# A change to a kernel

A Trainium2 kernel in raw Bass. Each change is traced through the code before it is run; then its result is given, and at the end why.

## The inputs

From the reference program:

~~~python
kernel_name = 'mk_adaln_ffn_d1_seqx_r2_032373'
_drawn_inputs = setup_inputs
def setup_inputs(seed: int=0):
    np.random.seed(seed)
    _w = jnp.asarray
    def _rec_inputs():
        import jax
        import jax.numpy as jnp
        _rk = jax.random.key(seed)
        x = -0.000125 + 0.9999 * jax.random.normal(jax.random.fold_in(_rk, 1), (2, 2048, 512), jnp.float32)
        _lenS = 2048 - jax.random.randint(jax.random.fold_in(_rk, 7), (2,), 0, max(1, 2048 // 4) + 1, jnp.int32)
        _lenS2 = 2048 - jax.random.randint(jax.random.fold_in(_rk, 8), (2,), 0, max(1, 2048 // 4) + 1, jnp.int32)
        cond_1024 = jax.random.uniform(jax.random.fold_in(_rk, 11), (2, 512), jnp.float32, 0.0, 0.999927)
        return (x, cond_1024)
    x, cond_1024 = _rec_inputs()
    def _L0_cond_setup():
        import jax, jax.numpy as jnp
        import numpy as np
        DT = 0.001
        key = jax.random.key(seed)
        k1, k2 = jax.random.split(key)
        inputs = jax.random.normal(k1, (16, 1024, 512), dtype=jnp.float32)
        initial_state = jax.random.uniform(k2, (16, 512), dtype=jnp.float32)
        return {'inputs': inputs, 'initial_state': initial_state}
    _L0_cond_all = _L0_cond_setup()
    _L0_cond_in = {k: v for k, v in _L0_cond_all.items() if k in ()}
    del _L0_cond_all
    def _L0_ffn_setup():
        import jax, jax.numpy as jnp
        import numpy as np
        B, S, D = (4, 1024, 512)
        N_EXPERTS, EXPERT_SIZE = (16, 128)
        WIDTH = N_EXPERTS * EXPERT_SIZE
        key = jax.random.key(seed)
        k_x, k_w1, k_w2, k_g = jax.random.split(key, 4)
        x = jax.random.normal(k_x, (B, S, D), dtype=jnp.float32)
        w1 = jax.random.normal(k_w1, (D, WIDTH), dtype=jnp.float32) / np.sqrt(D).astype(np.float32)
        b1 = jnp.zeros((WIDTH,), dtype=jnp.float32)
        w2 = jax.random.normal(k_w2, (WIDTH, D), dtype=jnp.float32) / np.sqrt(WIDTH).astype(np.float32)
        b2 = jnp.zeros((D,), dtype=jnp.float32)
        return {'x': x, 'w1': w1, 'b1': b1, 'w2': w2, 'b2': b2}
    _L0_ffn_all = _L0_ffn_setup()
    _L0_ffn_in = {k: v for k, v in _L0_ffn_all.items() if k in ('w1', 'b1', 'w2', 'b2')}
    del _L0_ffn_all
    return {'x': x, 'cond_1024': cond_1024, 'L0_ffn_w1': _L0_ffn_in['w1'], 'L0_ffn_b1': _L0_ffn_in['b1'], 'L0_ffn_w2': _L0_ffn_in['w2'], 'L0_ffn_b2': _L0_ffn_in['b2']}
def setup_inputs(seed=0):
    import zlib
    import numpy as np
    out = dict(_drawn_inputs(seed))
    spreads = {'L0_ffn_b1': (0.0, 0.8), 'L0_ffn_b2': (0.0, 0.8)}
    factors = {}
    for name, (base, spread) in spreads.items():
        noise = np.random.default_rng([zlib.crc32(name.encode()), seed]).standard_normal(out[name].shape)
        drawn = base * np.exp(spread * noise) if base else spread * noise
        out[name] = jnp.asarray(drawn.astype(out[name].dtype))
    for name, factor in factors.items():
        out[name] = (out[name] * factor).astype(out[name].dtype)
    return out
~~~

## The kernel

This version passes the check below. Parts that the changes do not touch are left out, as marked.

~~~python
from contextlib import ExitStack
import numpy as np
import concourse.bass as bass
from concourse import mybir
ALU = mybir.AluOpType
ACT = mybir.ActivationFunctionType
AXIS = mybir.AxisListType
F32 = mybir.dt.float32
BF16 = mybir.dt.bfloat16
I32 = mybir.dt.int32
P = 128
DT = 0.001
PER_DT = float(np.float32(1.0 / float(np.float32(DT))))
def spike_ffn(nc, x, x_turned, cond, cond_cols, w1, w_pairs, b1_cols, b2, out):
    B, S, D = x.shape
    F = w1.shape[1]
    BLK = S // P
    DC = D // P
    FC = F // P
    NE = B * DC
    ROWS = B * S
    XQ = 4
    TQ = BLK // XQ
    XH = 8
    TH = BLK // XH
    WQ = 4
    STRIP = 32
    STRIPS = P // STRIP
    BY_HAND = 8
    WARM = 8
    FAR = 4.0 * ROWS
    NEVER = 1.0e30
    assert BLK == 16 and D == 512 and B == 2 and F == 2048
    x_blk = x.rearrange("b (p t) d -> b p t d", t=BLK)
    out_blk = out.rearrange("b (p t) d -> b p t d", t=BLK)
    out_rows = out.rearrange("b s d -> (b s) d")
    x_rows = x.rearrange("b s d -> (b s) d")
    x_sixteen = x_turned.rearrange("b d (k t) -> (b d k) t", t=BLK)
    def piece(q):
        return slice(q * TQ, (q + 1) * TQ)
    with ExitStack() as ctx:
        def sb(name, shape, dt=F32):
            return ctx.enter_context(nc.sbuf_tensor(name, shape, dt))
        def sem(name):
            return ctx.enter_context(nc.semaphore(name))
        def psum(name):
            return ctx.enter_context(nc.psum_tensor(name, [P, 512], F32))
        x_sb = [sb(f"x_sb{b}", [P, BLK, D]) for b in range(B)]
        w_sb = sb("w_sb", [P, FC, 2, D])
        w1_sb = sb("w1_sb", [P, DC, F])
        total_two = [sb(f"total_two{b}", [P, TH, D]) for b in range(B)]
        total = [sb(f"total{b}", [P, D]) for b in range(B)]
        block_sum = sb("block_sum", [P, B, DC, P + 1])
        under = [sb(f"under{b}", [P, DC, P]) for b in range(B)]
        idle_part = sb("idle_part", [P, D])
        idle_base = sb("idle_base", [P, D])
        idle_row = sb("idle_row", [P, D])
        b2_row = sb("b2_row", [P, D])
        block_hot = [sb(f"block_hot{b}", [P, DC, P], BF16) for b in range(B)]
        block_hot_t = [sb(f"block_hot_t{b}", [P, DC, P], BF16) for b in range(B)]
        token_under = sb("token_under", [P, NE, BLK + 1], BF16)
        token_hot = sb("token_hot", [P, NE, BLK], BF16)
        many = sb("many", [P, BLK])
        many_run = [sb(f"many_run{b}", [P, BLK], BF16) for b in range(B)]
        grid = [sb(f"grid{b}", [P, 2 * BLK], BF16) for b in range(B)]
        member_run = [sb(f"member_run{b}", [P, DC], BF16) for b in range(B)]
        place_hot = [sb(f"place_hot{b}", [P, DC, P], BF16) for b in range(B)]
        facts_high = sb("facts_high", [P, NE, 3], BF16)
        facts_low = sb("facts_low", [P, NE, 3], BF16)
        w1_at = [sb(f"w1_at{b}", [P, 1], I32) for b in range(B)]
        place_fact = [sb(f"place_fact{b}", [P, 2]) for b in range(B)]
        place_slot = [sb(f"place_slot{b}", [P, P]) for b in range(B)]
        spk_t = sb("spk_t", [P, DC, P])
        ident = sb("ident", [P, P])
        ident_b = sb("ident_b", [P, P], BF16)
        ones_b = sb("ones_b", [P, P], BF16)
        upper_b = sb("upper_b", [P, P], BF16)
        up_to = sb("up_to", [P, P])
        ones = sb("ones", [P, P])
        token_keep = sb("token_keep", [P, DC * BLK], BF16)
        b1_col = sb("b1_col", [P, FC])
        relu_b1 = sb("relu_b1", [P, FC])
        minus_relu_b1 = sb("minus_relu_b1", [P, FC])
        start_c = sb("start_c", [P, NE])
        goal = sb("goal", [P, 2, NE])
# ... lines 86 to 129 left out
        w2_sb = w_sb[:, :, 1, :]
        hidden = [w_sb[:, m // 4, 0, m % 4 * P:(m % 4 + 1) * P] for m in range(FC)]
        table_row = [w_sb[:, 4 + c, 0, :] for c in range(DC)]
        new_row = w_sb[:, 8, 0, :]
        again = x_sb[0]
        own_x = again[:, 0, :]
        own_run = again[:, 1, :]
# ... lines 137 to 172 left out
        ps_checks = ps_table[DC - 1]
        x_in = [[sem(f"x_in{b}_{h}") for h in range(XH)] for b in range(B)]
        w_in = [sem(f"w_in{m}") for m in range(FC)]
        w2_first_in = sem("w2_first_in")
        w1_in = sem("w1_in")
        w1_got = [sem(f"w1_got{b}") for b in range(B)]
        start_in = sem("start_in")
        b1_in = sem("b1_in")
        b2_in = sem("b2_in")
        const_ready = sem("const_ready")
        ones_ready = sem("ones_ready")
        pool_step = sem("pool_step")
        dve_step = sem("dve_step")
        act_step = sem("act_step")
        scaled_ready = sem("scaled_ready")
        b1_ready = sem("b1_ready")
        relu_b1_ready = sem("relu_b1_ready")
        first_columns_ready = sem("first_columns_ready")
        table_hidden_ready = sem("table_hidden_ready")
        table_summed = sem("table_summed")
        table_rows_ready = sem("table_rows_ready")
        totals_ready = sem("totals_ready")
        totals_summed = sem("totals_summed")
        blocks_compared = sem("blocks_compared")
        sums_ready = sem("sums_ready")
        idle_part_cleared = sem("idle_part_cleared")
        b2_first_in = sem("b2_first_in")
        idle_part_ready = sem("idle_part_ready")
        sixteen_listed = sem("sixteen_listed")
        sixteen_got = [sem(f"sixteen_got{b}") for b in range(B)]
        token_ready = sem("token_ready")
        blocks_picked = sem("blocks_picked")
        blocks_turned = sem("blocks_turned")
        blocks_copied = sem("blocks_copied")
        tokens_counted = sem("tokens_counted")
        general_run = sem("general_run")
        general_before = sem("general_before")
        general_numbered = sem("general_numbered")
        given_back = sem("given_back")
        members_counted = sem("members_counted")
        members_before = sem("members_before")
        places_ready = sem("places_ready")
        places_summed = sem("places_summed")
        places_listed = sem("places_listed")
        slots_placed = sem("slots_placed")
        rows_summed = sem("rows_summed")
        rows_copied = sem("rows_copied")
        singles_listed = sem("singles_listed")
        general_listed = sem("general_listed")
        general_got = sem("general_got")
        odd_ready = sem("odd_ready")
        checks_summed = sem("checks_summed")
        redo_ready = sem("redo_ready")
        strip_first_ready = sem("strip_first_ready")
        strips_summed = sem("strips_summed")
        strips_copied = sem("strips_copied")
        idle_summed = sem("idle_summed")
        idle_copied = sem("idle_copied")
        idle_added = [[sem(f"idle_added{b}_{q}") for q in range(XQ)] for b in range(B)]
        idle_stored = [sem(f"idle_stored{b}") for b in range(B)]
        hidden_summed = sem("hidden_summed")
        hidden_ready = sem("hidden_ready")
        out_summed = sem("out_summed")
        row_ready = sem("row_ready")
        singles_scattered = sem("singles_scattered")
        general_scattered = sem("general_scattered")
        again_init_in = sem("again_init_in")
        again_turned = sem("again_turned")
        again_at_ready = sem("again_at_ready")
        again_got = sem("again_got")
        again_spk_ready = sem("again_spk_ready")
        again_spk_turned = sem("again_spk_turned")
        again_spk_copied = sem("again_spk_copied")
        again_hidden_summed = sem("again_hidden_summed")
        again_hidden_ready = sem("again_hidden_ready")
        again_out_summed = sem("again_out_summed")
        again_row_ready = sem("again_row_ready")
        again_scattered = sem("again_scattered")
        passed = sem("passed")
        loop_step = sem("loop_step")
        def over(ap, n):
            return ap.rearrange("p (t o) -> p t o", o=1).to_broadcast([P, ap.shape[1], n])
        def along(ap, m):
            return ap.rearrange("p (o k) -> p o k", o=1).to_broadcast([P, m, ap.shape[1]])
        def own(b):
            return slice(b * DC, (b + 1) * DC)
        def redo_count(eng):
            return eng.value_load(redo_i[0:1, 0:1], min_val=1, max_val=BLK + 1)
        block = ctx.enter_context(nc.Block())
        @block.sync
        def _(sp):
            def load_pair(m):
                sp.dma_start(w_sb[:, m, :, :], w_pairs[m * P:(m + 1) * P, :, :]).then_inc(w_in[m], 16)
            def load_x(h):
                b, half = h // XH, h % XH
                tokens = slice(half * TH, (half + 1) * TH)
                sp.dma_start(x_sb[b][:, tokens, :], x_blk[b, :, tokens, :]).then_inc(x_in[b][half], 16)
            sp.dma_start(w_sb[:, 0, 0, :], w_pairs[0:P, 0, :]).then_inc(w_in[0], 16)
            sp.dma_start(w_sb[:, 0, 1, :], w_pairs[0:P, 1, :]).then_inc(w2_first_in, 16)
            load_pair(1)
            sp.dma_start(start_c[:, :], cond_cols).then_inc(start_in, 16)
            load_x(0)
            load_pair(2)
            load_x(1)
            for m in range(3, 8):
                load_pair(m)
                load_x(2 * m - 4)
                if m < 7:
                    load_x(2 * m - 3)
            load_pair(8)
            load_x(11)
            load_x(12)
            load_pair(9)
            load_x(13)
            load_pair(10)
            load_x(14)
            load_x(15)
            for m in range(11, FC):
                load_pair(m)
            sp.dma_start(b2_row[:, :], b2.rearrange("(o d) -> o d", o=1).to_broadcast([P, D])).then_inc(b2_in, 16)
            def store_idle(b, q):
                sp.wait_ge(idle_added[b][q], 1)
                sp.dma_start(out_blk[b, :, piece(q), :], x_sb[b][:, piece(q), :]).then_inc(idle_stored[b], 16)
            for b, q in ((0, 0), (0, 2), (0, 3), (0, 1), (1, 0), (1, 1), (1, 2), (1, 3)):
                store_idle(b, q)
            for b in range(B):
                sp.wait_ge(idle_stored[b], 16 * XQ)
            sp.wait_ge(singles_scattered, 16 * NE)
            sp.wait_ge(general_scattered, 16)
        @block.gpsimd
        def _(pool):
            steps = [0]
            def chain(ins):
                steps[0] += 1
                ins.then_inc(pool_step, 1)
                pool.wait_ge(pool_step, steps[0])
            chain(pool.memset(ones[:, :], 1.0))
            pool.sem_inc(ones_ready, 1)
            chain(pool.memset(ident[:, :], 0.0))
            chain(pool.memset(ident_b[:, :], 0.0))
            chain(pool.memset(ones_b[:, :], 1.0))
            pool.iota(part_i[:, :], pattern=[[1, 1]], base=0, channel_multiplier=1).then_inc(const_ready, 1)
            pool.iota(name_i[:, :], pattern=[[1, P + 1]], base=0, channel_multiplier=0).then_inc(const_ready, 1)
            pool.iota(sixteen_i[:, :], pattern=[[P * P, NE]], base=0, channel_multiplier=P).then_inc(const_ready, 1)
            pool.affine_select(out=up_to[:, :], in_=ones[:, :], compare_op=ALU.is_ge, fill=0.0, base=0,
                               pattern=[[1, P]], channel_multiplier=-1).then_inc(const_ready, 1)
            pool.wait_ge(first_columns_ready, 1)
            pool.affine_select(out=ident[:, :], in_=ident[:, :], compare_op=ALU.not_equal, fill=1.0, base=0,
                               pattern=[[-1, P]], channel_multiplier=1).then_inc(const_ready, 1)
            pool.affine_select(out=ident_b[:, :], in_=ident_b[:, :], compare_op=ALU.not_equal, fill=1.0, base=0,
                               pattern=[[-1, P]], channel_multiplier=1).then_inc(const_ready, 1)
            pool.affine_select(out=upper_b[:, :], in_=ones_b[:, :], compare_op=ALU.is_gt, fill=0.0, base=0,
                               pattern=[[1, P]], channel_multiplier=-1).then_inc(const_ready, 1)
            last_row = pool.to_reg(ROWS - 1)
            def get_sixteens(b):
                pool.wait_ge(sixteen_listed, b + 1)
                for c in range(DC):
                    col = b * DC + c
                    pool.indirect_dma_start(out=rates[:, col, :], out_offset=None, in_=x_sixteen,
                                            in_offset=bass.IndirectOffsetOnAxis(ap=sixteen_at[:, col:col + 1], axis=0)
                                            ).then_inc(sixteen_got[b], 16)
            def get_w1(b):
                pool.wait_ge(places_listed, b + 1)
                pool.indirect_dma_start(out=w1_got_rows[b], out_offset=None, in_=w1,
                                        in_offset=bass.IndirectOffsetOnAxis(ap=w1_at[b][:, :], axis=0)
                                        ).then_inc(w1_got[b], 16)
            def add_row(to, row):
                pool.indirect_dma_start(out=out_rows, out_offset=bass.IndirectOffsetOnAxis(ap=to, axis=0),
                                        in_=row, in_offset=None, bounds_check=last_row, oob_is_err=False,
                                        compute_op=ALU.add).then_inc(singles_scattered, 16)
            def add_idle(b, begin, end):
                for t in range(begin, end):
                    chain(pool.tensor_tensor(x_sb[b][:, t, :], x_sb[b][:, t, :], idle_row[:, :], ALU.add))
                    if t % TQ == TQ - 1:
                        pool.sem_inc(idle_added[b][t // TQ], 1)
            get_sixteens(0)
            get_sixteens(1)
            get_w1(0)
            pool.wait_ge(idle_copied, 1)
            add_idle(0, 0, 5)
            get_w1(1)
            add_idle(0, 5, 8)
            pool.wait_ge(singles_listed, 1)
            for b in range(B):
                if b == 1:
                    pool.wait_ge(general_listed, 1)
                    pool.indirect_dma_start(out=general_x[:, :], out_offset=None, in_=x_rows,
                                            in_offset=bass.IndirectOffsetOnAxis(ap=from_general[:, :], axis=0)
                                            ).then_inc(general_got, 16)
                pool.wait_ge(idle_stored[b], 16 * XQ)
                for c in range(DC):
                    col = b * DC + c
                    pool.wait_ge(table_rows_ready, c + 1)
                    add_row(to_single[:, col:col + 1], table_row[c])
            pool.wait_ge(redo_ready, 1)
            redo = redo_count(pool)
            pool.wait_ge(row_ready, 1)
            pool.indirect_dma_start(out=out_rows, out_offset=bass.IndirectOffsetOnAxis(ap=to_general[:, :], axis=0),
                                    in_=new_row, in_offset=None, bounds_check=last_row, oob_is_err=False
                                    ).then_inc(general_scattered, 16)
            with pool.If(redo > 1):
                pool.wait_ge(singles_scattered, 16 * NE)
                pool.wait_ge(general_scattered, 16)
                pool.dma_start(w1_sb[:, :, :], w1.rearrange("(c p) f -> p c f", p=P)).then_inc(w1_in, 16)
                pool.dma_start(own_init, cond.rearrange("(o b) d -> o b d", o=1).to_broadcast([P, B, D])).then_inc(
                    again_init_in, 16)
                for b in range(B):
                    with pool.Fori(1, redo) as tile:
                        pool.wait_ge(again_at_ready, tile + b * BLK)
                        pool.sem_inc(passed, 1)
                        pool.indirect_dma_start(out=own_x, out_offset=None, in_=x_rows,
                                                in_offset=bass.IndirectOffsetOnAxis(ap=own_at_i[:, :], axis=0)
                                                ).then_inc(again_got, 16)
                        pool.wait_ge(again_row_ready, tile + b * BLK)
                        pool.sem_inc(passed, 1)
                        pool.indirect_dma_start(out=out_rows,
                                                out_offset=bass.IndirectOffsetOnAxis(ap=own_at_i[:, :], axis=0),
                                                in_=own_row, in_offset=None, bounds_check=last_row,
                                                oob_is_err=False).then_inc(again_scattered, 16)
                        pool.wait_ge(again_scattered, tile * 16 + b * BLK * 16)
                        pool.sem_inc(passed, 1)
                    pool.sem_inc(passed, 1)
                pool.sem_inc(passed, 1)
        @block.scalar
        def _(act):
            steps = [0]
            def chain(ins):
                steps[0] += 1
                ins.then_inc(act_step, 1)
                act.wait_ge(act_step, steps[0])
            act.dma_start(b1_col[:, :], b1_cols).then_inc(b1_in, 16)
            def table_chunk(m, part):
                act.wait_ge(w_in[m], 16)
                weights = table_hidden[:, m, part]
                chain(act.activation(weights, weights, ACT.Relu, bias=b1_col[:, m:m + 1], scale=PER_DT))
                act.activation(weights, weights, ACT.Identity, bias=minus_relu_b1[:, m:m + 1]).then_inc(table_hidden_ready, 1)
            def copy_blocks(b):
                act.wait_ge(blocks_turned, b + 1)
                act.activation(block_hot_t[b][:, :, :], ps_small[:, :].rearrange("p (c k) -> p c k", c=DC),
                               ACT.Copy).then_inc(blocks_copied, 1)
            def copy_sums(b):
                act.wait_ge(blocks_compared, b + 1)
                act.activation(block_sum[:, b, :, 1:P + 1], ps_turn[:, :].rearrange("p (c k) -> p c k", c=DC),
                               ACT.Copy).then_inc(sums_ready, 1)
            act.wait_ge(idle_part_cleared, 1)
# ... lines 418 to 423 left out
            for half in range(2):
                table_chunk(1, slice(half * 2 * P, (half + 1) * 2 * P))
            for m in range(2, FC):
                table_chunk(m, slice(0, D))
                if m == 6:
# ... lines 429 to 433 left out
                if m == 13:
# ... lines 435 to 437 left out
                    act.wait_ge(idle_summed, 1)
                    act.activation(idle_row[:, :], ps_idle[:, :], ACT.Copy).then_inc(idle_copied, 1)
            def relu_hidden(m, summed, count, ready):
                act.wait_ge(summed, count)
                act.activation(hidden[m], ps_hidden[m % 2][:, 0:P], ACT.Relu,
                               bias=b1_col[:, m:m + 1], scale=PER_DT).then_inc(ready, 1)
            act.wait_ge(table_summed, FC)
            act.activation(table_row[0], ps_table[0][:, :], ACT.Copy).then_inc(table_rows_ready, 1)
            for m in range(FC):
                relu_hidden(m, hidden_summed, m + 1, hidden_ready)
                if 1 <= m < DC:
# ... lines 449 to 451 left out
            with act.If(redo > 1):
                for b in range(B):
                    with act.Fori(1, redo) as tile:
                        act.wait_ge(again_spk_turned, tile + b * BLK)
                        act.activation(spk_t[:, :, :], ps_small[:, :].rearrange("p (c k) -> p c k", c=DC),
                                       ACT.Copy).then_inc(again_spk_copied, 1)
                        for m in range(FC):
                            relu_hidden(m, again_hidden_summed, tile * FC + (b * BLK * FC - FC + m + 1),
                                        again_hidden_ready)
                    act.sem_inc(passed, 1)
# ... lines 462 to 464 left out
        def _(dve):
            steps = [0]
            def chain(ins):
                steps[0] += 1
                ins.then_inc(dve_step, 1)
                dve.wait_ge(dve_step, steps[0])
# ... lines 471 to 484 left out
            def first_columns():
                dve.wait_ge(b1_in, 16)
                dve.tensor_scalar(minus_relu_b1[:, :], b1_col[:, :], -1.0, 0.0, ALU.mult, ALU.min).then_inc(b1_ready, 1)
                dve.wait_ge(w_in[0], 16)
                weights = table_hidden[:, 0, 0:P]
                chain(dve.tensor_scalar(weights, weights, PER_DT, b1_col[:, 0:1], ALU.mult, ALU.add))
                dve.wait_ge(b1_ready, 1)
                dve.tensor_scalar(weights, weights, 0.0, minus_relu_b1[:, 0:1], ALU.max, ALU.add).then_inc(
                    first_columns_ready, 1)
            def idle_by_hand(m):
                if m == 0:
                    dve.wait_ge(relu_b1_ready, 1)
                    dve.wait_ge(b2_first_in, 16)
                dve.wait_ge(w_in[m] if m > 0 else w2_first_in, 16)
                step = dve.scalar_tensor_tensor(out=idle_part[:, :], in0=w2_sb[:, m, :], scalar=relu_b1[:, m:m + 1],
                                                in1=idle_part[:, :], op0=ALU.mult, op1=ALU.add)
                if m < BY_HAND - 1:
                    chain(step)
                else:
                    step.then_inc(idle_part_ready, 1)
            def rise_levels():
                dve.wait_ge(start_in, 16)
                chain(dve.tensor_copy(start_t[:, :, :], along(start_c[:, :], 2)))
                chain(dve.tensor_tensor(below[:, :, :], start_t[:, :, :], goal[:, :, :], ALU.subtract))
                chain(dve.tensor_tensor(below[:, :, :], below[:, :, :], half_ulp[:, :, :], ALU.add))
# ... lines 510 to 520 left out
            def names():
                dve.wait_ge(const_ready, 3)
                chain(dve.tensor_copy(name_f[:, :], name_i[:, :]))
                chain(dve.tensor_copy(facts_low[:, :, 0:1].rearrange("p e o -> p (e o)"), part_i[:, :].to_broadcast([P, NE])))
                chain(dve.tensor_copy(sixteen_f[:, :], sixteen_i[:, :]))
                chain(dve.tensor_scalar(strip_i[:, :], part_i[:, :], STRIP - 1, None, ALU.bitwise_and))
                dve.tensor_scalar(strip_first[:, :], strip_i[:, :], 0.0, None, ALU.is_equal).then_inc(strip_first_ready, 1)
            def block_totals(b, begin, end):
                for h in range(begin, end):
                    dve.wait_ge(x_in[b][h], 16)
                    tokens = x_sb[b][:, h * TH:(h + 1) * TH, :]
                    if h == 0:
                        chain(dve.tensor_scalar(total_two[b][:, :, :], tokens, 0.0, None, ALU.max))
                    else:
                        chain(dve.scalar_tensor_tensor(out=total_two[b][:, :, :], in0=tokens, scalar=0.0,
                                                       in1=total_two[b][:, :, :], op0=ALU.max, op1=ALU.add))
# ... lines 537 to 539 left out
            def find_blocks(b):
                mine = own(b)
                dve.wait_ge(totals_summed, b + 1)
                chain(dve.tensor_tensor(under[b][:, :, :], ps_turn[:, :].rearrange("p (c k) -> p c k", c=DC),
                                        over(theta_sum[:, 0, mine], P), ALU.is_lt))
                dve.sem_inc(blocks_compared, 1)
                chain(dve.tensor_reduce(blocks_under[:, mine], under[b][:, :, :], AXIS.X, ALU.add))
                dve.scalar_tensor_tensor(out=sixteen_at[:, mine], in0=blocks_under[:, mine], scalar=float(P - 1),
                                         in1=sixteen_f[:, mine], op0=ALU.min, op1=ALU.add).then_inc(sixteen_listed, 1)
            def find_sums(b):
                mine = own(b)
                dve.wait_ge(sums_ready, b + 1)
                chain(dve.scalar_tensor_tensor(out=under[b][:, :, :], in0=under[b][:, :, :], scalar=DT,
                                               in1=block_sum[:, b, :, 1:P + 1], op0=ALU.mult, op1=ALU.mult))
                chain(dve.tensor_reduce(sum_at[:, mine], under[b][:, :, :], AXIS.X, ALU.max))
            def pick_blocks(b):
                dve.tensor_tensor(block_hot[b][:, :, :], over(blocks_under[:, own(b)], P), along(block_name, DC),
                                  ALU.is_equal).then_inc(blocks_picked, 1)
                chain(dve.tensor_scalar(facts_high[:, own(b), 2:3].rearrange("p e o -> p (e o)"), blocks_under[:, own(b)],
                                        float(BLK), float(b * S), ALU.mult, ALU.add))
            def find_tokens(b):
                mine = own(b)
                if b == B - 1:
                    dve.wait_ge(blocks_copied, B)
                dve.wait_ge(sixteen_got[b], 16 * DC)
                chain(dve.tensor_scalar(rate_home[b], rates[:, mine, :], 0.0, DT, ALU.max, ALU.mult))
                chain(dve.tensor_tensor_scan(climb_home[b].rearrange("p e t -> p (e t)"), token_keep[:, :],
                                             rate_home[b].rearrange("p e t -> p (e t)"), 0.0, ALU.mult, ALU.add))
                chain(dve.tensor_tensor(climb_home[b], climb_home[b], over(sum_at[:, mine], BLK), ALU.add))
                chain(dve.tensor_tensor(token_under[:, mine, 1:BLK], climb_home[b][:, :, 0:BLK - 1],
                                        over(theta[:, 0, mine], BLK - 1), ALU.is_lt))
                if b == 0:
                    chain(dve.tensor_tensor(token_hot[:, mine, :], token_under[:, mine, 0:BLK],
                                            token_under[:, mine, 1:BLK + 1], ALU.subtract))
                else:
                    chain(dve.tensor_tensor(under_home[b], climb_home[b][:, :, 0:BLK - 1], over(theta[:, 0, mine], BLK - 1),
                                            ALU.is_lt))
                    chain(dve.tensor_scalar(token_hot[:, mine, 0:1], under_home[b][:, :, 0:1], -1.0, 1.0, ALU.mult, ALU.add))
                    chain(dve.tensor_tensor(token_hot[:, mine, 1:BLK], under_home[b], token_under[:, mine, 2:BLK + 1],
                                            ALU.subtract))
                dve.sem_inc(token_ready, 1)
            def find_general(b):
                dve.wait_ge(tokens_counted, b + 1)
                chain(dve.tensor_scalar(many_home[b], ps_counts[b], 1.5, None, ALU.is_gt))
                chain(dve.tensor_tensor_scan(many_run[b][:, :], ones[:, 0:BLK], many_home[b], 0.0, ALU.mult, ALU.add))
                chain(dve.tensor_copy(grid[b][:, BLK:2 * BLK], ps_counts[b]))
                dve.sem_inc(general_run, 1)
            def number_general(b):
                dve.wait_ge(general_before, b + 1)
                chain(dve.scalar_tensor_tensor(out=grid[b][:, 0:BLK], in0=many_run[b][:, :], scalar=ps_before[b],
                                               in1=many_home[b], op0=ALU.add, op1=ALU.mult))
                dve.sem_inc(general_numbered, 1)
            def find_slots(b):
                mine = own(b)
                dve.wait_ge(given_back, b + 1)
                chain(dve.tensor_tensor(slot_home[b], ps_back[:, mine, 0:BLK], token_hot[:, mine, :], ALU.mult))
                with nc.allow_low_precision(reason="whole numbers that the type holds"):
                    chain(dve.tensor_reduce(facts_high[:, mine, 1:2].rearrange("p e o -> p (e o)"), slot_home[b],
                                            AXIS.X, ALU.add))
            def count_members(b):
                mine = own(b)
                chain(dve.tensor_scalar(member_home[b], facts_high[:, mine, 1:2].rearrange("p e o -> p (e o)"), 0.5, None,
                                        ALU.is_gt))
                chain(dve.tensor_tensor_scan(member_run[b][:, :], ones[:, 0:DC], member_home[b], 0.0, ALU.mult, ALU.add))
                dve.sem_inc(members_counted, 1)
                with nc.allow_low_precision(reason="whole numbers that the type holds"):
                    chain(dve.tensor_reduce(facts_low[:, mine, 2:3].rearrange("p e o -> p (e o)"),
                                            token_under[:, mine, 1:BLK], AXIS.X, ALU.add))
            def place_members(b):
                mine = own(b)
                dve.wait_ge(members_before, b + 1)
                chain(dve.scalar_tensor_tensor(out=place_home[b], in0=member_run[b][:, :], scalar=ps_members[b],
                                               in1=member_home[b], op0=ALU.add, op1=ALU.mult))
                chain(dve.tensor_tensor(place_hot[b][:, :, :], over(place_home[b], P), along(slot_name, DC), ALU.is_equal))
                dve.sem_inc(places_ready, 1)
            def list_places(b):
                dve.wait_ge(places_summed, b + 1)
                dve.tensor_copy(w1_at[b][:, :], ps_places[b][:, 0:1]).then_inc(places_listed, 1)
                dve.tensor_copy(place_fact[b][:, 1:2], ps_places[b][:, 2:3])
                dve.tensor_scalar(place_slot[b][:, :], slot_name, ps_places[b][:, 1:2], None, ALU.is_equal).then_inc(
                    slots_placed, 1)
            def list_singles():
                chain(dve.tensor_tensor(count_part[:, :, :], ps_back[:, :, BLK:2 * BLK], token_hot[:, :, :], ALU.mult))
                chain(dve.tensor_reduce(met[:, :], count_part[:, :, :], AXIS.X, ALU.add))
                chain(dve.tensor_tensor(row_at[:, :], facts_high[:, :, 2:3].rearrange("p e o -> p (e o)"),
                                        facts_low[:, :, 2:3].rearrange("p e o -> p (e o)"), ALU.add))
                chain(dve.tensor_scalar(not_single[:, :], met[:, :], 1.0, FAR, ALU.not_equal, ALU.mult))
                dve.tensor_tensor(to_single[:, :], row_at[:, :], not_single[:, :], ALU.add).then_inc(singles_listed, 1)
            def find_odd():
                dve.tensor_tensor(over_two[:, :].rearrange("p (b c) -> p b c", b=B), block_sum[:, :, :, P],
                                  theta_sum[:, 1, :].rearrange("p (b c) -> p b c", b=B), ALU.is_ge)
                chain(dve.tensor_scalar(under_zero[:, :], start_c[:, :], 0.0, float(2 * P), ALU.is_lt, ALU.mult))
                chain(dve.scalar_tensor_tensor(out=over_two[:, :], in0=over_two[:, :], scalar=float(2 * P), in1=under_zero[:, :],
                                               op0=ALU.mult, op1=ALU.add))
                chain(dve.tensor_reduce(checks[:, 3:4], over_two[:, :], AXIS.X, ALU.add))
            def count_crowd():
                chain(dve.tensor_tensor(checks[:, 0:1], many_run[0][:, BLK - 1:BLK], many_run[1][:, BLK - 1:BLK], ALU.add))
                for b in range(B):
                    chain(dve.tensor_copy(checks[:, b + 1:b + 2], member_run[b][:, DC - 1:DC]))
                dve.sem_inc(odd_ready, 1)
            def copy_rows():
                dve.wait_ge(rows_summed, 1)
                chain(dve.tensor_copy(slot_sums[:, :], ps_rows))
                dve.sem_inc(rows_copied, 1)
            def list_general():
                chain(dve.tensor_scalar(slot_count[:, :], slot_sums[:, 0:1], 1.0, None, ALU.max))
                chain(dve.reciprocal(slot_count[:, :], slot_count[:, :]))
                chain(dve.tensor_scalar(slot_row[:, :], slot_sums[:, 1:2], slot_count[:, 0:1], None, ALU.mult))
                chain(dve.tensor_scalar(none_far[:, :], slot_sums[:, 0:1], 0.5, FAR, ALU.is_lt, ALU.mult))
                dve.tensor_copy(from_general[:, :], slot_row[:, :])
                dve.tensor_tensor(to_general[:, :], slot_row[:, :], none_far[:, :], ALU.add).then_inc(general_listed, 1)
            def judge():
                dve.wait_ge(checks_summed, 1)
                chain(dve.tensor_scalar(crowd[:, :], ps_checks[:, 0:4], P + 0.5, float(BLK), ALU.is_gt, ALU.mult))
                chain(dve.tensor_reduce(redo_f[:, :], crowd[:, :], AXIS.X, ALU.max))
                dve.tensor_scalar(redo_i[:, :], redo_f[:, :], 1.0, None, ALU.add).then_inc(redo_ready, 1)
            def add_idle(b, begin, end):
                dve.wait_ge(idle_copied, 1)
                tokens = x_sb[b][:, begin:end, :]
                last = dve.tensor_tensor(tokens, tokens, along(ps_idle[:, :], end - begin), ALU.add)
                if end % TQ == 0:
                    last.then_inc(idle_added[b][end // TQ - 1], 1)
                else:
                    chain(last)
            first_columns()
            idle_by_hand(0)
            idle_by_hand(1)
            rise_levels()
            names()
            block_totals(0, 0, 2)
            idle_by_hand(2)
            block_totals(0, 2, 4)
            idle_by_hand(3)
            block_totals(0, 4, 6)
            idle_by_hand(4)
            block_totals(0, 6, XH)
            idle_by_hand(5)
            block_totals(1, 0, 1)
            find_blocks(0)
            pick_blocks(0)
            idle_by_hand(6)
            block_totals(1, 1, 3)
            idle_by_hand(7)
            block_totals(1, 3, 5)
            find_sums(0)
            block_totals(1, 5, 6)
            block_totals(1, 6, XH)
            find_tokens(0)
            find_blocks(1)
            find_general(0)
            pick_blocks(1)
            number_general(0)
            find_sums(1)
            find_slots(0)
            count_members(0)
            find_odd()
            place_members(0)
            list_places(0)
            find_tokens(1)
            add_idle(0, 8, 9)
            find_general(1)
            number_general(1)
            add_idle(0, 9, 10)
            find_slots(1)
            count_members(1)
            place_members(1)
            list_places(1)
            add_idle(0, 10, 12)
            add_idle(0, 12, 16)
            copy_rows()
            list_singles()
            list_general()
            for q in range(XQ):
                add_idle(1, q * TQ, (q + 1) * TQ)
            count_crowd()
            judge()
            dve.wait_ge(general_got, 16)
            dve.wait_ge(b2_in, 16)
            chain(dve.tensor_tensor(general_x[:, :], general_x[:, :], b2_row[:, :], ALU.add))
            dve.wait_ge(out_summed, 1)
            dve.tensor_tensor(new_row, ps_out[:, :], general_x[:, :], ALU.add).then_inc(row_ready, 1)
            def loop_chain(ins):
                ins.then_inc(loop_step, 1)
                dve.wait_ge(loop_step, 1)
                dve.sem_clear(loop_step)
            def round_down(to, sums):
                loop_chain(dve.tensor_copy(own_near, sums))
                loop_chain(dve.tensor_tensor(to, own_near, sums, ALU.is_gt))
                loop_chain(dve.tensor_tensor(to, own_near, to, ALU.subtract))
            def again_spikes(b, tile):
                dve.sem_inc(again_at_ready, 1)
                dve.wait_ge(again_got, tile * 16 + b * BLK * 16)
                loop_chain(dve.tensor_scalar(own_rate, own_x, 0.0, DT, ALU.max, ALU.mult))
                loop_chain(dve.tensor_tensor(own_run, own_run, own_rate, ALU.add))
                loop_chain(dve.tensor_tensor(own_rate, own_run, own_before, ALU.add))
                loop_chain(dve.tensor_tensor(own_rate, own_rate, own_init[:, b, :], ALU.add))
                round_down(own_floor, own_rate)
                loop_chain(dve.tensor_tensor(own_floor, own_floor, end_floor, ALU.min))
                loop_chain(dve.tensor_tensor(own_rate, end_floor, own_floor, ALU.subtract))
                loop_chain(dve.scalar_tensor_tensor(out=own_floor, in0=own_rate, scalar=is_last[:, 0:1], in1=own_floor,
                                                    op0=ALU.mult, op1=ALU.add))
                loop_chain(dve.tensor_tensor(own_spk, own_floor, old_floor, ALU.subtract))
                dve.sem_inc(again_spk_ready, 1)
                loop_chain(dve.tensor_copy(old_floor, own_floor))
                loop_chain(dve.tensor_scalar(own_token[:, :], own_token[:, :], 1.0, None, ALU.add))
                loop_chain(dve.tensor_scalar(is_last[:, :], own_token[:, :], BLK - 1.0, None, ALU.is_equal))
                dve.wait_ge(again_out_summed, tile + b * BLK)
                loop_chain(dve.tensor_tensor(own_row, ps_out[:, :], b2_row[:, :], ALU.add))
                loop_chain(dve.tensor_tensor(own_row, own_row, own_x, ALU.add))
                dve.sem_inc(again_row_ready, 1)
                dve.wait_ge(again_scattered, tile * 16 + b * BLK * 16)
                loop_chain(dve.tensor_scalar(own_at[:, :], own_at[:, :], 1.0, None, ALU.add))
                loop_chain(dve.tensor_copy(own_at_i[:, :], own_at[:, :]))
            dve.wait_ge(redo_ready, 1)
            redo = redo_count(dve)
            for b in range(B):
                dve.wait_ge(idle_stored[b], 16 * XQ)
            with dve.If(redo > 1):
                dve.wait_ge(again_init_in, 16)
                for b in range(B):
                    dve.wait_ge(again_turned, b + 1)
                    loop_chain(dve.tensor_scalar(own_before, ps_turn[:, :], DT, None, ALU.mult))
                    loop_chain(dve.tensor_scalar(own_after, ps_met[:, :], DT, None, ALU.mult))
                    loop_chain(dve.tensor_tensor(own_rate, own_before, own_init[:, b, :], ALU.add))
                    round_down(old_floor, own_rate)
                    loop_chain(dve.tensor_tensor(own_rate, own_after, own_init[:, b, :], ALU.add))
                    round_down(end_floor, own_rate)
                    loop_chain(dve.memset(own_run, 0.0))
                    loop_chain(dve.memset(own_token[:, :], 0.0))
                    loop_chain(dve.memset(is_last[:, :], 0.0))
                    loop_chain(dve.tensor_scalar(own_at[:, :], part_i[:, :], float(BLK), float(b * S), ALU.mult, ALU.add))
                    loop_chain(dve.tensor_copy(own_at_i[:, :], own_at[:, :]))
                    with dve.Fori(1, redo) as tile:
                        again_spikes(b, tile)
                    dve.sem_inc(passed, 1)
                dve.sem_inc(passed, 1)
            dve.sem_inc(passed, 1)
        @block.tensor
        def _(pe):
            def parts_ready(m, end):
                if m == 0:
                    return end - 1
                return DC - 1 + (end + 1) // 2 if m == 1 else DC + m
            def table_part(m, begin, end):
                if m == 0 and end == 1:
                    pe.wait_ge(first_columns_ready, 1)
                else:
                    pe.wait_ge(table_hidden_ready, parts_ready(m, end))
                if m == 0:
                    pe.wait_ge(w2_first_in, 16)
                for c in range(begin, end):
                    last = pe.matmul(ps_table[c][:, :], table_hidden[:, m, c * P:(c + 1) * P], w2_sb[:, m, :],
                                     start=(m == 0), stop=(m == FC - 1))
                if end == DC:
                    last.then_inc(table_summed, 1)
            def table_chunk(m):
                table_part(m, 0, DC)
            def add_strips(begin, end):
                pe.wait_ge(relu_b1_ready, 1)
                for k in range(begin, end):
                    m = BY_HAND + k
                    strip = slice(k % STRIPS * STRIP, (k % STRIPS + 1) * STRIP)
                    if m < FC:
                        pe.wait_ge(w_in[m], 16)
                        pe.matmul(ps_idle[strip, :], relu_b1[:, m:m + 1].to_broadcast([P, STRIP]), w2_sb[:, m, :],
                                  start=(k < STRIPS), stop=(m > FC - STRIPS))
                    else:
                        pe.wait_ge(idle_part_ready, 1)
                        pe.matmul(ps_idle[strip, :], ones[:, 0:STRIP], idle_part[:, :],
                                  start=False, stop=True).then_inc(strips_summed, 1)
            def join_strips():
                pe.wait_ge(strips_copied, 1)
                pe.wait_ge(strip_first_ready, 1)
                pe.matmul(ps_idle[:, :], strip_first[:, 0:1].to_broadcast([P, P]), idle_base[:, :],
                          start=True, stop=True).then_inc(idle_summed, 1)
            def sum_totals(b):
                pe.wait_ge(totals_ready, b + 1)
                if b > 0:
                    pe.wait_ge(sums_ready, b)
                else:
                    pe.wait_ge(const_ready, 4)
                for c in range(DC):
# ... lines 822 to 824 left out
            def turn_blocks(b):
                pe.wait_ge(blocks_picked, b + 1)
                if b == 0:
                    pe.wait_ge(const_ready, 6)
                else:
                    pe.wait_ge(blocks_copied, b)
                for c in range(DC):
                    last = pe.matmul(ps_small[:, c * P:(c + 1) * P], block_hot[b][:, c, :], ident_b[:, :], start=True, stop=True)
                last.then_inc(blocks_turned, 1)
            def count_tokens(b):
                pe.wait_ge(token_ready, b + 1)
                for c in range(DC):
                    last = pe.matmul(ps_counts[b], block_hot[b][:, c, :], token_hot[:, b * DC + c, :],
                                     start=(c == 0), stop=(c == DC - 1))
                last.then_inc(tokens_counted, 1)
            def count_before(b):
                pe.wait_ge(general_run, b + 1)
                pe.wait_ge(const_ready, 7)
                last = pe.matmul(ps_before[b], upper_b[:, :], many_run[b][:, BLK - 1:BLK], start=True, stop=(b == 0))
                if b > 0:
                    last = pe.matmul(ps_before[b], ones_b[:, :], many_run[0][:, BLK - 1:BLK], start=False, stop=True)
                last.then_inc(general_before, 1)
            def give_back(b):
                pe.wait_ge(general_numbered, b + 1)
                pe.wait_ge(blocks_copied, b + 1)
                for c in range(DC):
                    last = pe.matmul(ps_back[:, b * DC + c, :], block_hot_t[b][:, c, :], grid[b][:, :], start=True, stop=True)
                last.then_inc(given_back, 1)
            def count_members(b):
                pe.wait_ge(members_counted, b + 1)
                pe.wait_ge(sums_ready, B)
                pe.matmul(ps_members[b], upper_b[:, :], member_run[b][:, DC - 1:DC], start=True, stop=True).then_inc(
                    members_before, 1)
            def sum_places(b):
                pe.wait_ge(places_ready, b + 1)
                for facts in (facts_high, facts_low):
                    for c in range(DC):
                        last = pe.matmul(ps_places[b], place_hot[b][:, c, :], facts[:, b * DC + c, :],
                                         start=(facts is facts_high and c == 0), stop=(facts is facts_low and c == DC - 1))
                last.then_inc(places_summed, 1)
            def sum_rows():
                pe.wait_ge(slots_placed, B)
                for b in range(B):
                    last = pe.matmul(ps_rows, place_slot[b][:, :], place_fact[b][:, :], start=(b == 0), stop=(b == B - 1))
                last.then_inc(rows_summed, 1)
            def general_first(m):
                if m >= 2:
                    pe.wait_ge(hidden_ready, m - 1)
                for b in range(B):
                    last = pe.matmul(ps_hidden[m % 2][:, 0:P], w1_got_rows[b][:, m * P:(m + 1) * P], place_slot[b][:, :],
                                     start=(b == 0), stop=(b == B - 1))
                last.then_inc(hidden_summed, 1)
            def general_second(m):
                if m == 0:
                    pe.wait_ge(table_rows_ready, 1)
                pe.wait_ge(hidden_ready, m + 1)
                last = pe.matmul(ps_out[:, :], hidden[m], w2_sb[:, m, :], start=(m == 0), stop=(m == FC - 1))
                if m == FC - 1:
                    last.then_inc(out_summed, 1)
            def sum_checks():
                pe.wait_ge(odd_ready, 1)
                pe.wait_ge(table_rows_ready, DC)
                pe.matmul(ps_checks[:, 0:4], ones[:, :], checks[:, :], start=True, stop=True).then_inc(checks_summed, 1)
            def first_layer(ready, base):
                for m in range(FC):
                    if m >= 2:
                        pe.wait_ge(ready, base + m - 1)
                    for c in range(DC):
                        last = pe.matmul(ps_hidden[m % 2][:, 0:P], w1_sb[:, c, m * P:(m + 1) * P],
                                         spk_t[:, c, :], start=(c == 0), stop=(c == DC - 1))
                    yield last
            def second_layer(ready, base):
                for m in range(FC):
                    pe.wait_ge(ready, base + m + 1)
                    last = pe.matmul(ps_out[:, :], hidden[m], w2_sb[:, m, :], start=(m == 0), stop=(m == FC - 1))
                return last
            pe.wait_ge(ones_ready, 1)
# ... lines 902 to 920 left out
            count_before(0)
            add_strips(STRIPS, FC - BY_HAND + 1)
            give_back(0)
            turn_blocks(1)
# ... lines 925 to 949 left out
            general_first(1)
            for m in range(FC):
                general_second(m)
                if m + 2 < FC:
                    general_first(m + 2)
                if m == 10:
# ... lines 956 to 958 left out
            with pe.If(redo > 1):
                pe.wait_ge(row_ready, 1)
                pe.wait_ge(w1_in, 16)
                for b in range(B):
# ... lines 963 to 967 left out
                    with pe.Fori(1, redo) as tile:
# ... lines 969 to 972 left out
                        pe.wait_ge(again_spk_copied, tile + b * BLK)
                        base = tile * FC + (b * BLK * FC - FC)
                        for last in first_layer(again_hidden_ready, base):
                            last.then_inc(again_hidden_summed, 1)
# ... lines 977 to 980 left out
def kernel(**inputs):
# ... lines 982 to 986 left out
    B, S, D = x.shape
# ... lines 988 to 998 left out
    for name, value in layouts.items():
        a = np.ascontiguousarray(value)
        arrays[f"in_{name}"] = a
        args.append(nc.dram_tensor(f"in_{name}", a.shape, mybir.dt.from_np(a.dtype), kind="ExternalInput").ap())
    out = nc.dram_tensor("out", (B, S, D), mybir.dt.float32, kind="ExternalOutput").ap()
# ... lines 1004 to 1007 left out
~~~

## The check

Each version is built for the chip and then run in the instruction-level simulator with its race detector on. The run must end, and the outputs must be finite and agree with the reference within bounds. A version can fail by a data race, a semaphore race, a deadlock, NaN or inf, wrong values, a read of memory that it has not written, or a refusal by the build. The simulator fills memory that was never written with NaN and refuses most reads of bytes that still belong to an earlier tile.

## Change 1, to the kernel above

~~~diff
--- before.py
+++ after.py
@@ -26,6 +26,7 @@
     WQ = 4
     STRIP = 32
     STRIPS = P // STRIP
+    RAW = (1, 2)
     BY_HAND = 8
     WARM = 8
     FAR = 4.0 * ROWS
@@ -228,6 +229,8 @@
         strips_copied = sem("strips_copied")
         idle_summed = sem("idle_summed")
         idle_copied = sem("idle_copied")
+        raw_stored = sem("raw_stored")
+        raw_added = sem("raw_added")
         idle_added = [[sem(f"idle_added{b}_{q}") for q in range(XQ)] for b in range(B)]
         idle_stored = [sem(f"idle_stored{b}") for b in range(B)]
         hidden_summed = sem("hidden_summed")
@@ -293,10 +296,16 @@
             def store_idle(b, q):
                 sp.wait_ge(idle_added[b][q], 1)
                 sp.dma_start(out_blk[b, :, piece(q), :], x_sb[b][:, piece(q), :]).then_inc(idle_stored[b], 16)
-            for b, q in ((0, 0), (0, 2), (0, 3), (0, 1), (1, 0), (1, 1), (1, 2), (1, 3)):
+            sp.wait_ge(w_in[FC - 1], 16)
+            for q in RAW:
+                for h in range(q * TQ // TH, (q + 1) * TQ // TH):
+                    sp.wait_ge(x_in[0][h], 16)
+                sp.dma_start(out_blk[0, :, piece(q), :], x_sb[0][:, piece(q), :]).then_inc(raw_stored, 16)
+            for b, q in ((0, 0), (0, 3), (1, 0), (1, 1), (1, 2), (1, 3)):
                 store_idle(b, q)
             for b in range(B):
-                sp.wait_ge(idle_stored[b], 16 * XQ)
+                sp.wait_ge(idle_stored[b], 16 * (XQ if b else XQ - len(RAW)))
+            sp.wait_ge(raw_added, 16 * len(RAW))
             sp.wait_ge(singles_scattered, 16 * NE)
             sp.wait_ge(general_scattered, 16)
         @block.gpsimd
@@ -347,11 +356,14 @@
                         pool.sem_inc(idle_added[b][t // TQ], 1)
             get_sixteens(0)
             get_sixteens(1)
+            pool.wait_ge(idle_copied, 1)
+            pool.wait_ge(raw_stored, 16 * len(RAW))
+            for q in RAW:
+                pool.dma_start(out_blk[0, :, piece(q), :], along(idle_row[:, :], TQ), accum_op=ALU.add
+                               ).then_inc(raw_added, 16)
             get_w1(0)
-            pool.wait_ge(idle_copied, 1)
-            add_idle(0, 0, 5)
+            add_idle(0, 0, TQ)
             get_w1(1)
-            add_idle(0, 5, 8)
             pool.wait_ge(singles_listed, 1)
             for b in range(B):
                 if b == 1:
@@ -359,7 +371,8 @@
                     pool.indirect_dma_start(out=general_x[:, :], out_offset=None, in_=x_rows,
                                             in_offset=bass.IndirectOffsetOnAxis(ap=from_general[:, :], axis=0)
                                             ).then_inc(general_got, 16)
-                pool.wait_ge(idle_stored[b], 16 * XQ)
+                pool.wait_ge(idle_stored[b], 16 * (XQ if b else XQ - len(RAW)))
+                pool.wait_ge(raw_added, 16 * len(RAW))
                 for c in range(DC):
                     col = b * DC + c
                     pool.wait_ge(table_rows_ready, c + 1)
@@ -696,16 +709,15 @@
             place_members(0)
             list_places(0)
             find_tokens(1)
-            add_idle(0, 8, 9)
+            add_idle(0, 12, 13)
             find_general(1)
             number_general(1)
-            add_idle(0, 9, 10)
+            add_idle(0, 13, 14)
             find_slots(1)
             count_members(1)
             place_members(1)
             list_places(1)
-            add_idle(0, 10, 12)
-            add_idle(0, 12, 16)
+            add_idle(0, 14, 16)
             copy_rows()
             list_singles()
             list_general()
@@ -753,7 +765,8 @@
             dve.wait_ge(redo_ready, 1)
             redo = redo_count(dve)
             for b in range(B):
-                dve.wait_ge(idle_stored[b], 16 * XQ)
+                dve.wait_ge(idle_stored[b], 16 * (XQ if b else XQ - len(RAW)))
+                dve.wait_ge(raw_added, 16 * len(RAW))
             with dve.If(redo > 1):
                 dve.wait_ge(again_init_in, 16)
                 for b in range(B):
~~~

### Trace

1. The hunks in order.
 - `RAW = (1, 2)` is a new constant.
 - Semaphores `raw_stored` and `raw_added` are new.
 - sync: waits `w_in[15]`, then `x_in[0][h]` for q=1,2, stores raw `x_sb[0]` pieces 1 and 2 to `out_blk[0]` with `raw_stored`; drops `store_idle(0,2)` and `store_idle(0,1)`; the end waits change to 32 for b=0 and 64 for b=1, plus `raw_added` 32.
 - gpsimd: after `get_sixteens(1)`, waits `idle_copied` and `raw_stored` 32, then two accumulating DMAs of `idle_row` into `out_blk[0]`; `get_w1(0)` now follows; `add_idle(0, 0, 4)` replaces 0..5 and 5..8.
 - gpsimd scatter: waits `idle_stored[b]` 32/64 and `raw_added` 32.
 - vector: `add_idle(0, 12, 13)`, `(13, 14)`, `(14, 16)` replace tokens 8..16.
 - vector tail: the same changed waits.

2. Piece arithmetic. TQ = 16/4 = 4, TH = 16/8 = 2. q=1 covers tokens 4..7, `range(4//2, 8//2)` = h 2,3. q=2 covers tokens 8..11, h 4,5. Each `x_in[0][h]` gets one increment of 16 from `load_x`, h=0..7 for b=0. The raw store therefore reads landed bytes on all 128 partitions.

3. Does anything write `x_sb[0]` tokens 4..11 while the raw store reads? gpsimd now adds tokens 0..3 only, vector tokens 12..15 only. `block_totals` reads x and writes `total_two`; part of it is left out, but printed lines write only totals. The redo path reuses `again = x_sb[0]`, with `own_x` token 0 and `own_run` token 1; other own_ views lie in omitted lines 137 to 172 and may reach tokens 4..11. Those writes on vector come after `raw_added` 32. `raw_added` was issued after gpsimd waited `raw_stored` 32, so the store read has completed. The same goes for gpsimd's `own_init` load, behind the scatter waits. Homes such as `rate_home`, `climb_home`, `many_home` have definitions out of sight; if they lay in x_sb[0], the old adds to tokens 8..11 would have had to be ordered with them too, and the printed lines show no such placement.

4. Are homes for b=0 perhaps placed in memory freed by earlier timing? The new read of tokens 4..11 runs from sync after `w_in[15]`. In the old kernel pieces 1 and 2 stayed live until their stores, later than now. A buffer overlay valid only after `idle_stored[0]` would still be after `raw_added` through the changed waits on gpsimd and vector. pe has its redo loop behind `w1_in`, which follows `singles_scattered` on gpsimd.

5. Idle flags. `store_idle(0,0)` waits `idle_added[0][0]`: gpsimd t=3 gives t%4==3, `sem_inc(idle_added[0][0])`. `store_idle(0,3)` waits `idle_added[0][3]`: vector ends 13, 14 chain, and 16%4==0 increments index 3. Does that last increment cover tokens 12 and 13? Both earlier adds were chained on `dve_step`, so they completed before the last began. b=1 gets q 0..3 as before. `idle_added[0][1]` and `[0][2]` are neither incremented nor waited.

6. Counts. `idle_stored[0]` total: two stores, 32; waits ask 16*(4-2)=32. `idle_stored[1]`: 64, asked 64. `raw_stored`: 32, asked 32. `raw_added`: 32, asked 32. Every wait asks for the full total, so two DMAs in flight sharing one semaphore give no ambiguity: the full sum means both landed.

7. Legality of the accumulating DMA. The Trainium skill's page "DMA: Bandwidth & Descriptors" ties accumulation to SWDGE, and gpsimd issues it. Destination `out_blk[0, :, piece(q), :]` is [128, 4, 512] in DRAM, each element named once. Source `along(idle_row, 4)`: `p (o k) -> p o k` broadcast to [P, 4, 512], step 0 on the middle dimension within one partition; a source may repeat. Partition stays dim 0, last dim contiguous. Dtypes are both F32, no cast. Descriptors: 128*4 = 512 runs of 2 KiB, 32 per engine; modest. `accum_op=ALU.add` is a new keyword; `add_row` uses `compute_op` on the indirect form. Is the name accepted by plain `dma_start`? The printed lines show no other plain accumulating DMA; the Trainium skill does not say the keyword. It stays a small risk.

8. Ordering of the accumulation. The same page warns that an accumulate reads its destination and writes later, and nothing holds the bytes. Accesses to pieces 1 and 2 of `out[0]`: raw store, accumulate, then singles and general scatters. Raw store to accumulate: `pool.wait_ge(raw_stored, 32)`. The two accumulates hit disjoint tokens. Accumulate to `add_row`: `pool.wait_ge(raw_added, 32)` stands before the c loop, for b=0 already. `idle_stored[1]` still gates b=1 rows. General scatter is on gpsimd afterwards. Redo scatters follow.

9. Source of the accumulate: `idle_row` written by act with `idle_copied` 1, waited just before. Does a later write of `idle_row` exist? None is printed. Its content is what the removed adds used. Vector adds from `ps_idle` instead, under its own `idle_copied` wait, the old pattern.

10. Could the new waits before `get_w1(0)` form a cycle? gpsimd blocks on `idle_copied`, which act gives at m == 13 after `idle_summed`. `idle_summed` needs pe's `join_strips`, after `add_strips`, which in pe order follows `count_before(0)`: that needs `general_run` 1 from vector `find_general(0)`, which needs `tokens_counted` and `find_tokens(0)`, fed by `get_sixteens(0)` already issued. Next `give_back(0)` and `turn_blocks(1)` need `number_general(0)` and `pick_blocks(1)`. Where does `join_strips()` stand, in omitted 925 to 949?

11. What could depend on `get_w1(0)`? `w1_got[0]` is waited by pe in an omitted place, naturally before `general_first(0)`. For a cycle, `join_strips` would have to come after that wait. In the old code gpsimd issued `get_w1(0)` before `idle_copied`, so such an order was not excluded by gpsimd. But `get_w1(1)` stood after `add_idle(0, 0, 5)`, thus after `idle_copied`, and `general_first` needs both b parts (`for b in range(B)`), so `join_strips` comes before `w1_got[1]`. A wait on `w1_got[0]` alone ahead of the join would have no use, as `general_first` consumes both together. Vector never waits `w1_got` in print; `list_places(0)` waits `places_summed` and then increments. `strips_copied` comes from act or another omitted line, before act's wait.

12. The other leg: `raw_stored` needs sync to pass `w_in[15]` and `x_in[0]`, all issued on sync unconditionally before. Is `w_in[15]` incremented once by 16? `load_pair(15)` does that. No cycle with gpsimd.

13. Values: x plus idle in DRAM equals x plus idle in SBUF, one fp32 add. `add_row` adds on top in both. `general_x` comes from `x_rows`, independent of `out`. Rows replaced by the general scatter come with `bounds_check`. The removed vector adds left no reader of their results: only the stores. Does the general scatter race with `add_row`? It is distinct rows by `to_single`/`to_general`, unchanged.

14. Weighing. Semaphore totals match and each DRAM access pair that shares bytes of the two pieces is ordered. The riskiest access is the accumulate onto the raw rows, closed on one side by `pool.wait_ge(raw_stored, 16 * len(RAW))` and on the other by `pool.wait_ge(raw_added, 16 * len(RAW))`. Residual risk: the builder's acceptance of the plain accumulating form, and the omitted pe order. The forecast is a pass.

Verdict before the run: it passes the check (chance of passing: 85 in 100).

### Result

The version passed the check. It also gave the right result on a Trainium2 chip.

## Why change 1 passed

A near version deadlocked:

~~~text
DeadlockException: Deadlock detected!
simulate(): machine quiescent with 5 timeline(s) still parked — deadlock:
  The program has branches, so an instruction said to be still to come may never run.
  Core 0: DVE is stuck at I-919 (EventSemaphore, just before kernel.py:773): idle_stored0 (Sem199) is 32 and must be >= 64. Everything found on this core that adds to it has run; SP I-97 (DMACopy, kernel.py:298) is the last in program order.
  Core 0: SP is stuck at I-1822 (EventSemaphore): barrier_Pool_Activation_PE_DVE_SP_release (Sem97) is 0 and must be >= 1. PL I-1825 (EventSemaphore) would add 4, but comes 1 instruction after I-1824, where PL is stuck.
[cut]
~~~

From that version to this one:

~~~diff
--- before.py
+++ after.py
@@ -766,5 +766,6 @@
             redo = redo_count(dve)
             for b in range(B):
-                dve.wait_ge(idle_stored[b], 16 * XQ)
+                dve.wait_ge(idle_stored[b], 16 * (XQ if b else XQ - len(RAW)))
+                dve.wait_ge(raw_added, 16 * len(RAW))
             with dve.If(redo > 1):
                 dve.wait_ge(again_init_in, 16)
~~~

Two of the four first-batch stores moved from `idle_stored[0]` to `raw_stored`, because `RAW = (1, 2)`. So `idle_stored[0]` now receives only 2 × 16 = 32 in total, while `idle_stored[1]` still receives 64. Any wait left at `16 * XQ` for b = 0 can never be met.

The easiest one to miss stands in the vector tail, before `dve.If(redo > 1)`, so it runs even when nothing is redone. The near version left it, and the message says so: DVE is stuck because `idle_stored0` is 32 and must be at least 64, with every increment found having run. This version asks `16 * (XQ if b else XQ - len(RAW))`, which is 32, and adds `dve.wait_ge(raw_added, 16 * len(RAW))`. The sync and gpsimd waits ask the same totals.

The other risk is memory order. The Trainium skill's page "DMA: Bandwidth & Descriptors" says an accumulating DMA reads its destination and writes it later, with nothing holding the bytes. Here `pool.wait_ge(raw_stored, 16 * len(RAW))` orders the raw stores before the accumulates, and `pool.wait_ge(raw_added, 16 * len(RAW))` orders the accumulates before `add_row`. Both waits ask the full total. The same page allows accumulation only from GpSimd, which issues it.

The trace in hindsight. The forecast was right. Step 6 decided it, with totals of 32, 64, 32 and 32 matching the waits, and step 8 closed the accumulate on both sides. Step 7 left the builder's acceptance of the plain `accum_op` form open; the pass settles it. Steps 10 and 11 partly rested on left-out pe lines: that no wait on `w1_got[0]` comes before the join was a guess, and the completed run settles that no such cycle exists. Step 3 could not see every buffer view placed in `x_sb[0]`. The simulator reported no race there on the path that was run; the redo branch may not have run. The separately reported chip result was also right.

To carry over. When stores are moved from one semaphore to another, recompute the final total of the old semaphore and check every wait on it on every engine, including unconditional waits just before a rarely taken branch; then order the accumulating DMA on both sides by full completion counts.
